# A change to a kernel

A Trainium2 kernel in raw Bass. Each change is traced through the code before it is run; then its result is given, and at the end why.

## The inputs

The reference program's inputs, by name, type and shape:

~~~text
x: float32 [8, 128, 256]
ctx_2048: float32 [8, 128, 256]
L0_attn_wq: float32 [256, 2048]
L0_attn_wk: float32 [256, 2048]
L0_attn_wv: float32 [256, 2048]
L0_attn_conv_q: float32 [4, 2048]
L0_attn_conv_k: float32 [4, 2048]
L0_attn_conv_v: float32 [4, 2048]
L0_attn_wfa: float32 [256, 128]
L0_attn_wfb: float32 [128, 16]
L0_attn_wb: float32 [256, 16]
L0_attn_wga: float32 [256, 128]
L0_attn_wgb: float32 [128, 2048]
L0_attn_a_log: float32 [16]
L0_attn_dt_bias: float32 [16]
L0_attn_o_norm_w: float32 [128]
L0_attn_wo: float32 [2048, 256]
L0_attn_ln1_w: float32 [256]
L0_attn_ln2_w: float32 [256]
L0_attn_w_gate: float32 [256, 1024]
L0_attn_w_up: float32 [256, 1024]
L0_attn_w_down: float32 [1024, 256]
L0_xattn_gamma: float32 []
L0_ffn_w_router: float32 [64, 256]
L0_ffn_w_gate: float32 [64, 256, 192]
L0_ffn_w_up: float32 [64, 256, 192]
L0_ffn_w_down: float32 [64, 192, 256]
L0_ffn_w_sh_gate: float32 [256, 192]
L0_ffn_w_sh_up: float32 [256, 192]
L0_ffn_w_sh_down: float32 [192, 256]
~~~

## The kernel

This version passes the check below. Parts that the changes do not touch are left out, as marked.

~~~python
from contextlib import ExitStack
import concourse.bass as bass
from concourse import mybir
ACT = mybir.ActivationFunctionType
ALU = mybir.AluOpType
F32 = mybir.dt.float32
BF16 = mybir.dt.bfloat16
F16 = mybir.dt.float16
U32 = mybir.dt.uint32
AX_X = mybir.AxisListType.X
P = 128
B = 8
D = 256
KD = D // P
TOK = B * P
H = 16
HALF = TOK // 2
I1 = 1024
NI = I1 // P
XH = 8
XD = P // XH
# ... lines 22 to 27 stand in the diff
GRP = P // C
NG = E // GRP
RING = 7
XG = 4
QB = 32
NQ = P // QB
LOGQ = 5
# ... lines 35 to 41 stand in the diff
HT_CONV, HT_G, HT_SB, HT = 0, 12, 12 + B, 12 + 2 * B
def constant_table(np):
    r = np.arange(P)[:, None]
    c = np.arange(P)[None, :]
    j = np.arange(QB)[None, :]
    t = np.zeros((P, NCONST), np.float32)
    def put(name, v):
        a, b = CONST[name]
        t[:, a:b] = v
    put("ident", r == c)
    put("incl", r <= c)
    put("strict", r > c)
    put("before", r < c)
    put("ylevel", np.concatenate([(((r % QB) >> (k + 1)) == (j >> (k + 1))) & ((r >> k) % 2 == 1) & ((j >> k) % 2 == 0)
                                  for k in range(1, LOGQ)], axis=1))
    put("identc", (r % QB) == j)
# ... lines 58 to 64 stand in the diff
    if not isinstance(count, int) or count > 0:
        eng.wait_ge(sem, count)
def clear_semaphores(nc, sems):
# ... lines 68 to 78 left out
class Room:
    def __init__(self, arena, start):
        self.arena, self.at = arena, start
    def take(self, *shape):
        n = 1
        for s in shape:
            n *= s
        v = self.arena[:, self.at:self.at + n]
        self.at += n
        assert self.at <= self.arena.shape[1], self.at
        if len(shape) == 2:
            v = v.rearrange("p (a b) -> p a b", b=shape[1])
        elif len(shape) == 3:
            v = v.rearrange("p (a b c) -> p a b c", b=shape[1], c=shape[2])
        elif len(shape) == 4:
            v = v.rearrange("p (a b c d) -> p a b c d", b=shape[1], c=shape[2], d=shape[3])
        return v
def halves(v):
    return v.rearrange("p b t -> p (b t)")
def build_prepare(nc, a, fixed, room, ps):
# ... lines 99 to 112 left out
    sm = room.take(6, B)
    spt, sp1, spr = room.take(2, B, H), room.take(2, B, H), room.take(2, B, H)
    cexp = room.take(4)
    consts, x0, hT, lowg, heads = fixed["consts"], fixed["x0"], fixed["hT"], fixed["lowg"], fixed["heads"]
    def const(name):
        return consts[:, CONST[name][0]:CONST[name][1]]
    hps = ps[:, 0:2 * TOK].rearrange("p (k n) -> p k n", k=KD)
    tps = ps[:, 4 * HALF:4 * HALF + 3 * 64].rearrange("p (j r) -> p j r", j=3)
# ... lines 121 to 124 left out
    with ExitStack() as ctx:
        def sem(name):
            made.append(ctx.enter_context(nc.semaphore(name)))
            return made[-1]
# ... lines 129 to 221 left out
        def _(pe):
            pe.wait_ge(c_in, 16)
            pe.wait_ge(w_in, W_ALL)
            ident = const("ident")
# ... lines 226 to 247 left out
def build_delta(nc, a, fixed, room, ps, wo, wo_in):
    consts, hT, lowg, heads, o_all = fixed["consts"], fixed["hT"], fixed["lowg"], fixed["heads"], fixed["o_all"]
# ... lines 250 to 253 left out
    def const(name):
        return consts[:, CONST[name][0]:CONST[name][1]]
# ... lines 256 to 261 left out
    ident, incl = const("ident"), const("incl")
# ... lines 263 to 274 left out
    rest = room.take(B, P)
# ... lines 276 to 296 left out
    def bank(v, n):
        return v[:, n * HB:(n + 1) * HB, :]
# ... lines 299 to 301 left out
    with ExitStack() as ctx:
        def sem(name):
            made.append(ctx.enter_context(nc.semaphore(name)))
            return made[-1]
# ... lines 306 to 344 left out
            def body(h, par, front, middle, solve, tail):
                f, s = h + 1, h - 1
                if front and more(f + 1):
                    sp.wait_ge(kproj_done, f + 1)
                    sp.nop(nofuse=True)
                    load(wk, "wk", f + 1, wk_in)
                    sp.wait_ge(qproj_done, f + 1)
                    sp.nop(nofuse=True)
                    load(wq, "wq", f + 1, wq_in)
                if middle and more(h + 1):
                    sp.wait_ge(vproj_done, h + 1)
                    sp.nop(nofuse=True)
                    load(wv, "wv", h + 1, wv_in)
                if solve and more(s + 1):
                    sp.wait_ge(gproj_done, s + 1)
                    sp.nop(nofuse=True)
                    load_gate(s + 1)
# ... lines 362 to 368 left out
        def _(pe):
# ... lines 370 to 383 left out
            def tiles(dst, lhs, rhs):
                for b in range(B):
                    for q in range(NQ):
                        s = slice(q * QB, (q + 1) * QB)
                        last = nc.tensor.matmul(dst[s, b, :], lhs[s, b, :], rhs[s, b, :], start=True, stop=True,
                                                tile_position=(q * QB, q * QB))
                return last
            def pairs(dst, dq, lhs, rhs, lq):
                for b in range(B):
                    for q in (0, 2):
                        i, o = slice((lq + q) * QB, (lq + q + 1) * QB), slice((dq + q) * QB, (dq + q + 1) * QB)
                        last = nc.tensor.matmul(dst[o, b, :], lhs[i, b, :], rhs[i, b, :], start=True, stop=True,
                                                tile_position=((lq + q) * QB, (dq + q) * QB))
                return last
            def body(h, par, front, middle, solve, tail):
# ... lines 399 to 488 left out
                def some(n):
# ... lines 490 to 896 left out
                    nc.gpsimd.tensor_tensor(gm, dec, over_b(const("before"), P), ALU.mult).then_inc(strict_made, 1)
# ... lines 898 to 911 left out
def build_mlp(nc, a, fixed, room, ps, wo, wo_in):
    consts, x0, o_all, x1 = fixed["consts"], fixed["x0"], fixed["o_all"], fixed["x1"]
    ident = consts[:, CONST["ident"][0]:CONST["ident"][1]]
# ... lines 915 to 923 left out
    sg = [room.take(TOK) for _ in range(2)]
    ln2 = room.take(KD)
    ms, rms = room.take(B), room.take(B)
    tmp = room.take(B)
    with ExitStack() as ctx:
        def sem(name):
            return ctx.enter_context(nc.semaphore(name))
# ... lines 931 to 933 left out
        gate_done, up_done, sg_made, m_made = sem("gate_done"), sem("up_done"), sem("sg_made"), sem("m_made")
# ... lines 935 to 987 left out
        def _(dve):
            for b in range(B):
                if b % 2 == 0:
                    dve.wait_ge(oproj_done, b // 2 + 1)
                nc.vector.tensor_tensor(xa[:, b, :], x0[:, b, :], tok_cols(b), ALU.add).then_inc(xa_made, 1)
# ... lines 993 to 995 left out
            for c in range(NI):
                dve.wait_ge(sg_made, c + 1)
                dve.wait_ge(up_done, c + 1)
                nc.vector.tensor_tensor(mT[:, c, :], sg[c % 2], up_ps(c), ALU.mult).then_inc(m_made, 1)
# ... lines 1000 to 1005 left out
        def _(act):
# ... lines 1007 to 1013 left out
            for k in range(KD):
                nc.scalar.activation(h2T[:, k, :], hps[:, k, :], ACT.Copy, scale=ln2[:, k:k + 1]).then_inc(h2T_made, 1)
            for c in range(NI):
                act.wait_ge(gate_done, c + 1)
                if c >= 2:
                    act.wait_ge(m_made, c - 1)
                nc.scalar.activation(sg[c % 2], gate_ps(c), ACT.Silu).then_inc(sg_made, 1)
        @block.gpsimd
        def _(pool):
            pool.wait_ge(ms_made, B)
            nc.gpsimd.tensor_scalar(tmp, ms, 1.0 / D, 1e-6, ALU.mult, ALU.add).then_inc(pool_step, 1)
            pool.wait_ge(pool_step, 1)
            nc.gpsimd.tensor_tensor(rms, tmp, fixed["mhalf"].broadcast_to([P, B]), ALU.pow).then_inc(rms_made, 1)
            pool.wait_ge(x_in, 48)
            nc.gpsimd.tensor_tensor(xr, xr, xa, ALU.add).then_inc(xr_made, 1)
def layernorm_stats(nc, dve, pool_like, x, stats, mv, done, step):
    for b in range(B):
        nc.vector.bn_stats(stats[:, b, :], x[:, b, :]).then_inc(step, 1)
    for b in range(B):
        dve.wait_ge(step, b + 1)
        nc.vector.bn_aggr(mv[:, b, :], stats[:, b, :]).then_inc(done, 1)
def gate_up_loads(sp, a, ring, g, slot, arrived):
    wgu = ring["wgu"][slot]
    for j, name in enumerate(("e_gate", "e_up")):
        sp.dma_start(wgu[:, j].rearrange("p e k n -> p e (k n)"),
                     a[name].rearrange("(g e) (p k) n -> g p e (k n)", e=GRP, k=KD)[g]).then_inc(arrived, 16)
def down_load(sp, a, ring, g, slot, arrived):
    wd = ring["wd"][slot]
# ... lines 1042 to 1048 stand in the diff
    NJ = XH // 2
    yq = room.take(B, D)
    stats, mv = room.take(B, 6), room.take(B, 2)
# ... lines 1052 to 1054 left out
    cb = fixed["ctx"]
    cm = [room.take(XH, D) for _ in range(2)]
    cT = [room.take(2, XH, XD + 1) for _ in range(2)]
# ... lines 1058 to 1064 stand in the diff
        return ps[:, i * HALF:(i + 1) * HALF]
    res_ps = bank(4)[:, 0:2 * XH * (XD + 1)].rearrange("p (q h c) -> p q h c", q=2, h=XH)
    cT_ps = bank(5)[:, 0:2 * P].rearrange("p (l h c) -> p l h c", l=2, h=XH)
    rT_ps = bank(6)[:, 0:D]
    NU = NJ * 2
    with ExitStack() as ctx:
        def sem(name):
            return ctx.enter_context(nc.semaphore(name))
        stat_step, stat_made, r_step, r_made, yq_made = sem("xstat_step"), sem("xstat_made"), sem("xr_step"), sem("xr_made"), sem("yq_made")
        gam_in, cb_in, yb_made, cm_made = sem("gam_in"), [sem("ctx_first_in"), sem("ctx_rest_in")], sem("yb_made"), sem("cm_made")
# ... lines 1075 to 1081 stand in the diff
        def sequences(eng, body):
            body(0, 0, False)
            body(1, 1, False)
# ... lines 1085 to 1090 left out
        def _(sp):
            sp.dma_start(gam, a["gamma"].partition_broadcast(P)).then_inc(gam_in, 16)
            rows = a["ctx"].rearrange("b p l -> p b l")
            sp.dma_start(cb[:, 0:2, :], rows[:, 0:2, :]).then_inc(cb_in[0], 16)
            sp.dma_start(cb[:, 2:B, :], rows[:, 2:B, :]).then_inc(cb_in[1], 16)
# ... lines 1096 to 1109 stand in the diff
            nc.gpsimd.tensor_scalar(r1, mv[:, :, 1], 1e-5, None, ALU.add).then_inc(r_step, 1)
            pool.wait_ge(r_step, 1)
            nc.gpsimd.tensor_tensor(r2, r1, mhalf.broadcast_to([P, B]), ALU.pow).then_inc(r_step, 1)
            pool.wait_ge(r_step, 2)
            nc.gpsimd.tensor_scalar(r3, r2, XD ** -0.5, None, ALU.mult).then_inc(r_made, 1)
            def body(b, par):
                if not (isinstance(b, int) and b < 2):
                    pool.wait_ge(s_done, NU * b - NU)
                pool.wait_ge(yq_made, B)
                pool.nop(nofuse=True)
                nc.gpsimd.tensor_copy(yb[par], yq[:, b, :]).then_inc(yb_made, 1)
                pool.wait_ge(ctx_in(b), 16)
                pool.nop(nofuse=True)
                for n in range(2):
                    hs = slice(n * XH // 2, (n + 1) * XH // 2)
                    nc.gpsimd.tensor_tensor(cm[par][:, hs, :], cb[:, b, :].unsqueeze(1).broadcast_to([P, XH // 2, D]),
                                            headmask[:, hs].unsqueeze(2).broadcast_to([P, XH // 2, D]), ALU.mult).then_inc(cm_made, 1)
# ... lines 1127 to 1173 left out
            def body(b, par, last_one):
                for un in range(NU):
                    transposes(b, un)
                    if un + 2 < NU:
                        scores(b, par, un + 2)
                    elif not last_one:
                        if un + 2 == NU:
                            start(b + 1, 1 - par)
                        scores(b + 1, 1 - par, un + 2 - NU)
                    if un:
                        values(b, par, un - 1)
                    elif not (isinstance(b, int) and b == 0):
                        values(b - 1, 1 - par, NU - 1)
                    if un == 1 and not (isinstance(b, int) and b == 0):
                        result_T(b - 1)
                    if un == NU // 2 and not last_one:
                        ctx_T(b + 1, 1 - par)
# ... lines 1191 to 1199 left out
        def _(dve):
# ... lines 1201 to 1222 left out
            def divide(b):
                dve.wait_ge(res_done, NU * b + NU)
                need(dve, rT_done, b)
                nc.vector.reciprocal(rec, res_ps[:, :, :, XD:XD + 1]).then_inc(rec_made, 1)
                dve.wait_ge(rec_made, b + 1)
                nc.vector.tensor_tensor(ret, res_ps[:, :, :, 0:XD], rec.broadcast_to([P, 2, XH, XD]), ALU.mult).then_inc(ret_made, 1)
            def add(b):
                dve.wait_ge(rT_done, b + 1)
                nc.vector.scalar_tensor_tensor(x1[:, b, :], rT_ps, gam, x1[:, b, :], ALU.mult, ALU.add).then_inc(x2_made, 1)
            def body(b, par, last_one):
                started = not (isinstance(b, int) and b == 0)
                for un in range(NU):
                    copy_T(b, un)
                    if un + 2 < NU:
                        maxima(b, un + 2)
                    elif not last_one:
                        maxima(b + 1, un + 2 - NU)
                    if un == 0 and started:
                        divide(b - 1)
                    if un == 2 and started:
                        add(b - 1)
                    if un == NU // 2 and not last_one:
                        copy_ctx(b + 1, 1 - par)
# ... lines 1246 to 1253 left out
            def body(b, par):
                for un in range(NU):
                    act.wait_ge(max_made, NU * b + un + 1)
                    need(act, pT_done, NU * b + un - 1)
                    for o in range(2):
                        last = nc.scalar.activation(pr[un % 2][:, o, :], bank(un % 2)[:, o * D:(o + 1) * D], ACT.Exp,
                                                    bias=nmax[:, un % 2, o:o + 1])
                    last.then_inc(exp_made, 1)
# ... lines 1262 to 1265 left out
                body(i * 2 + 1, 1)
def build_route(nc, a, fixed, room, ps, scratch):
    consts, x2, mhalf = fixed["consts"], fixed["x1"], fixed["mhalf"]
# ... lines 1269 to 1320 stand in the diff
            for k in range(KD):
                last = nc.tensor.transpose(wps[:, k, :], wr[0:E, k * P:(k + 1) * P], ident[0:E, 0:E])
            last.then_inc(wrT_done, 1)
            for b in range(B):
                pe.wait_ge(xf_made, b + 1)
                for k in range(KD):
                    last = nc.tensor.transpose(hps[:, k, b * P:(b + 1) * P], xf[:, b, k * P:(k + 1) * P], ident)
            last.then_inc(xfT_done, 1)
            pe.wait_ge(wrT_made, 1)
            pe.wait_ge(xfT_made, KD)
            for b in range(B):
                for k in range(KD):
# ... lines 1333 to 1347 stand in the diff
                for b2 in range(b + 1):
                    last = nc.tensor.matmul(pps[:, b, :], beforeb if b2 == b else onesb, mb[:, b2, :],
# ... lines 1350 to 1357 stand in the diff
                                            wsd[0:IH, c, :], start=(c == 0), stop=(c == 1))
            last.then_inc(sh_done, 1)
        @block.scalar
        def _(act):
            nc.scalar.activation(onesb, const("ones"), ACT.Copy).then_inc(cvt, 1)
            nc.scalar.activation(beforeb, const("before"), ACT.Copy).then_inc(cvt, 1)
            act.wait_ge(wrT_done, 1)
            nc.scalar.activation(wrT, wps, ACT.Copy).then_inc(wrT_made, 1)
            act.wait_ge(xfT_done, 1)
            for k in range(KD):
# ... lines 1368 to 1373 stand in the diff
                    act.wait_ge(sh_m_made, 1)
                nc.scalar.activation(ssg[0:IH], ps[0:IH, 0:TOK], ACT.Silu).then_inc(sh_sg_made, 1)
        @block.vector
        def _(dve):
            n = [0]
            def then(ins):
                n[0] += 1
                ins.then_inc(step, 1)
                dve.wait_ge(step, n[0])
            layernorm_stats(nc, dve, None, x2, stats, mv, stat_made, stat_step)
            dve.wait_ge(r_step, 2)
            for b in range(B):
                nc.vector.tensor_scalar(xf[:, b, :], x2[:, b, :], mv[:, b, 0:1], r2[:, b:b + 1],
                                        ALU.subtract, ALU.mult).then_inc(xf_made, 1)
            dve.wait_ge(lg_done, 1)
            then(nc.vector.tensor_copy(lg, lps))
            for b in range(B):
# ... lines 1391 to 1571 stand in the diff
    "x": "x", "ctx": "ctx_2048", "wq": "L0_attn_wq", "wk": "L0_attn_wk", "wv": "L0_attn_wv", "conv_q": "L0_attn_conv_q",
    "conv_k": "L0_attn_conv_k", "conv_v": "L0_attn_conv_v", "wfa": "L0_attn_wfa", "wfb": "L0_attn_wfb", "wb": "L0_attn_wb",
# ... lines 1574 to 1579 left out
ARENA = 53200
def decoder_kernel(nc, a, out, scratch):
    with ExitStack() as ctx:
        arena = ctx.enter_context(nc.sbuf_tensor("arena", [P, ARENA], F32))
        psum = ctx.enter_context(nc.psum_tensor("psum", [P, 8 * HALF], F32))
        wo_in = ctx.enter_context(nc.semaphore("wo_in"))
        ring_in = [ctx.enter_context(nc.semaphore(f"ring_in{i}")) for i in range(RING)]
        ps = psum[:, :]
        base = Room(arena, 0)
        fixed = {"consts": base.take(NCONST), "mhalf": base.take(1), "onw": base.take(1), "x0": base.take(B, D)}
# ... lines 1590 to 1595 left out
        clear_semaphores(nc, build_prepare(nc, a, fixed, prep, ps))
        fixed["o_all"] = base.take(H, TOK)
        split = (KD + 1) * TOK // D
        wo = [Room(arena, low).take(split, D), Room(arena, ARENA - (H - split) * D).take(H - split, D)]
        clear_semaphores(nc, build_delta(nc, a, fixed, base, ps, wo, wo_in))
        assert base.at <= ARENA - (H - split) * D
        fixed["x1"] = Room(arena, low).take(B, D)
        build_mlp(nc, a, fixed, Room(arena, after_prepare + H * TOK), ps, wo, wo_in)
        rest = Room(arena, low + B * D)
        ring = {"wgu": [], "wd": []}
# ... lines 1606 to 1617 stand in the diff
    import numpy as np
    import concourse.bacc as bacc
    from concourse.bass_utils import run_bass_kernel_spmd
    nc = bacc.Bacc("TRN2", target_bir_lowering=False, num_devices=1)
    arrays, a = {}, {}
    for name, full in NAMES.items():
        v = np.ascontiguousarray(inputs[full])
        if v.ndim == 0:
# ... lines 1626 to 1636 stand in the diff
~~~

## The check

Each version is built for the chip and then run in the instruction-level simulator with its race detector on. The run must end, and the outputs must be finite and agree with the reference within bounds. A version can fail by a data race, a semaphore race, a deadlock, NaN or inf, wrong values, a read of memory that it has not written, or a refusal by the build. The simulator fills memory that was never written with NaN and refuses most reads of bytes that still belong to an earlier tile.

## Change 1, to the kernel above

~~~diff
--- before.py
+++ after.py
@@ -22,6 +22,7 @@
 E = 64
 K4 = 4
 C = 32
+ROW = D + E
 SLOTS = E * C
 I2 = 192
 IH = I2 // 2
@@ -35,7 +36,8 @@
 CONST = {}
 _at = 0
 for _name, _n in (("ident", P), ("incl", P), ("strict", P), ("ylevel", (LOGQ - 1) * QB), ("identc", QB), ("level0", QB),
-                  ("diag", P), ("ones", P), ("iota", E), ("before", P), ("headmask", XH)):
+                  ("diag", P), ("ones", P), ("iota", E), ("before", P), ("headmask", XH),
+                  ("ranks", C), ("place", 1), ("batch", B), ("quarter", GRP)):
     CONST[_name] = (_at, _at + _n)
     _at += _n
 NCONST = _at
@@ -58,7 +60,11 @@
     put("level0", ((r % QB) // 2 == j // 2) & (j % 2 == 1) & (r % 2 == 0))
     put("diag", r // QB == c // QB)
     put("ones", 1.0)
-    put("iota", np.arange(E)[None, :])
+    put("iota", np.arange(E).reshape(NG, GRP).T.reshape(1, E))
+    put("ranks", np.arange(C)[None, :])
+    put("place", r + 1)
+    put("batch", np.arange(B)[None, :])
+    put("quarter", r // C == np.arange(GRP)[None, :])
     put("headmask", r // XD == np.arange(XH)[None, :])
     return t
 def need(eng, sem, count):
@@ -1042,7 +1048,7 @@
     sp.dma_start(wd[0:IH].rearrange("p e c n -> p e (c n)"),
                  a["e_down"].rearrange("(g e) (p c) n -> g p e (c n)", e=GRP, c=2)[g]).then_inc(arrived, 16)
 LOADS = 3 * 16
-def build_cross(nc, a, fixed, room, ps, ring, ring_in, scratch):
+def build_cross(nc, a, fixed, room, ps, ring, ring_in):
     consts, x1, mhalf = fixed["consts"], fixed["x1"], fixed["mhalf"]
     ident = consts[:, CONST["ident"][0]:CONST["ident"][1]]
     headmask = consts[:, CONST["headmask"][0]:CONST["headmask"][1]]
@@ -1058,7 +1064,6 @@
     pr = [room.take(2, D) for _ in range(2)]
     prT = [room.take(2, 2, P) for _ in range(2)]
     nmax = room.take(2, 2)
-    zeros = room.take(D)
     ret = room.take(2, XH, XD)
     rec = room.take(2, XH, 1)
     def bank(i):
@@ -1075,7 +1080,6 @@
         cT_done, cT_made, ones_made = sem("cT_done"), sem("cT_made"), sem("cT_ones_made")
         s_done, max_made, exp_made, pT_done, pT_made, res_done = sem("score_done"), sem("max_made"), sem("xexp_made"), sem("pT_done"), sem("pT_made"), sem("res_done")
         rec_made, ret_made, rT_done, x2_made = sem("rec_made"), sem("ret_made"), sem("rT_done"), sem("x2_made")
-        zeros_made, zeros_out = sem("zeros_made"), sem("zeros_out")
         block = ctx.enter_context(nc.Block())
         def ctx_in(b):
             return cb_in[0] if isinstance(b, int) and b < 2 else cb_in[1]
@@ -1096,14 +1100,8 @@
             for g in range(RING):
                 gate_up_loads(sp, a, ring, g, g, ring_in[g])
                 down_load(sp, a, ring, g, g, ring_in[g])
-            sp.wait_ge(zeros_made, 1)
-            sp.dma_start(scratch["rows"].rearrange("(g p) d -> p g d", p=P),
-                         zeros.unsqueeze(1).broadcast_to([P, SLOTS // P, D])).then_inc(zeros_out, 16)
-            sp.dma_start(scratch["results"][SLOTS:SLOTS + 1], zeros[0:1]).then_inc(zeros_out, 16)
-            sp.wait_ge(zeros_out, 32)
         @block.gpsimd
         def _(pool):
-            nc.gpsimd.memset(zeros, 0.0).then_inc(zeros_made, 1)
             for par in range(2):
                 nc.gpsimd.memset(cT[par][:, :, :, XD:XD + 1], 1.0).then_inc(ones_made, 1)
             pool.wait_ge(stat_made, B)
@@ -1269,52 +1267,68 @@
     def const(name):
         return consts[:, CONST[name][0]:CONST[name][1]]
     ident = const("ident")
+    idf32, idx = fixed["idf"], fixed["idx"]
+    xfT = fixed["xfT"]
     xf = room.take(B, D)
-    xfT = fixed["xfT"]
-    wr = room.take(D)
     wrT = room.take(KD, E)
     stats, mv = room.take(B, 6), room.take(B, 2)
     r1, r2 = room.take(B), room.take(B)
     lg = room.take(B, E)
     top = room.take(B, 8)
-    idx = room.take(B, 8).bitcast(U32)
-    idf = room.take(B, K4)
+    choice = room.take(B, 8).bitcast(U32)
+    cf = room.take(B, K4)
     ex = room.take(B, K4)
     sm = room.take(B, 1)
-    oh = [room.take(B, E) for _ in range(K4)]
-    tmp = [room.take(B, E) for _ in range(2)]
-    m2 = tmp
+    wfull = room.take(B, E)
+    oh = [room.take(B, E // 2).bitcast(BF16) for _ in range(K4)]
+    m2 = [room.take(B, E // 2).bitcast(BF16) for _ in range(2)]
     mb = room.take(B, E // 2).bitcast(BF16)
     onesb = room.take(P // 2).bitcast(BF16)
     beforeb = room.take(P // 2).bitcast(BF16)
+    tmp = [room.take(B, E) for _ in range(2)]
+    mf = tmp[0]
+    wr = tmp[1].rearrange("p b e -> p (b e)")[:, 0:D]
     pos = room.take(K4, B)
-    val, sl, sf = room.take(K4, B), room.take(K4, B), room.take(K4, B)
-    wtok, slots = fixed["wtok"], fixed["slots"]
+    ohp = [room.take(B, C // 2).bitcast(BF16) for _ in range(K4)]
+    both = room.take(2, TOK)
+    who = [both.rearrange("p c n -> p (c n)")[:, j * B * E:(j + 1) * B * E].bitcast(BF16).rearrange("p (f n) -> p f n", f=2)
+           for j in range(K4)]
     wsg = room.take(KD, I2)
     wsu = room.take(KD, I2)
     wsd = room.take(2, D)
     ssg = room.take(TOK)
-    smT = room.take(2, TOK)
+    smT = both
     with ExitStack() as ctx:
         def sem(name):
             return ctx.enter_context(nc.semaphore(name))
         wr_in, stat_step, stat_made, r_step, xf_made = sem("wr_in"), sem("rstat_step"), sem("rstat_made"), sem("rr_step"), sem("xf_made")
         wrT_done, wrT_made, xfT_done, xfT_made, lg_done = sem("wrT_done"), sem("wrT_made"), sem("xfT_done"), sem("xfT_made"), sem("lg_done")
-        step, ex_in, ex_made, m_made, pos_done, slots_made = sem("route_step"), sem("ex_in"), sem("rexp_made"), sem("choice_made"), sem("pos_done"), sem("slots_made")
+        step, ex_in, ex_made, m_made, pos_done = sem("route_step"), sem("ex_in"), sem("rexp_made"), sem("choice_made"), sem("pos_done")
+        oh_made, who_made, ohp_made, table_done, wfull_made = sem("one_hot_made"), sem("who_made"), sem("ohp_made"), sem("table_done"), sem("wfull_made")
         rows_out, cvt, ws_in = sem("rows_out"), sem("bf16_made"), sem("ws_in")
-        sh_gate_done, sh_up_done, sh_sg_made, sh_m_made, sh_done, base_made = (
-            sem("sh_gate_done"), sem("sh_up_done"), sem("sh_sg_made"), sem("sh_m_made"), sem("sh_done"), sem("base_made"))
+        sh_gate_done, sh_up_done, sh_sg_made, sh_m_made, sh_done = (
+            sem("sh_gate_done"), sem("sh_up_done"), sem("sh_sg_made"), sem("sh_m_made"), sem("sh_done"))
+        idx_made, wexp_in, wexp_made = sem("idx_made"), sem("wexp_in"), sem("wexp_made")
         block = ctx.enter_context(nc.Block())
         hps = ps[:, 0:2 * TOK].rearrange("p (k n) -> p k n", k=KD)
         wps = ps[:, 4 * HALF:4 * HALF + KD * E].rearrange("p (k e) -> p k e", k=KD)
         lps = ps[:, 5 * HALF:6 * HALF].rearrange("p (b e) -> p b e", b=B)
         pps = ps[:, 6 * HALF:7 * HALF].rearrange("p (b e) -> p b e", b=B)
+        tps = ps[:, 7 * HALF:7 * HALF + 2 * NG].rearrange("p (f g) -> p f g", f=2)
+        rows = scratch["rows"][1:TOK + 1].rearrange("(b t) c -> t b c", t=P)
         @block.sync
         def _(sp):
             sp.dma_start(wr[0:E], a["w_router"]).then_inc(wr_in, 16)
             for dst, name in ((wsg, "sh_gate"), (wsu, "sh_up")):
                 sp.dma_start(dst, a[name].rearrange("(k p) n -> p k n", p=P)).then_inc(ws_in, 16)
             sp.dma_start(wsd[0:IH], a["sh_down"].rearrange("(c p) n -> p c n", p=IH)).then_inc(ws_in, 16)
+            sp.dma_start(scratch["rows"][0:1], a["tokens"][TOK:TOK + ROW].rearrange("(o c) -> o c", o=1)).then_inc(rows_out, 16)
+            sp.wait_ge(xf_made, B)
+            sp.dma_start(rows[:, :, 0:D], xf).then_inc(rows_out, 16)
+            sp.wait_ge(wfull_made, 1)
+            with nc.allow_non_contiguous_dma(reason="64 weights per token"):
+                sp.dma_start(rows[:, :, D:ROW], wfull).then_inc(rows_out, 16)
+            sp.wait_ge(rows_out, 48)
         @block.tensor
         def _(pe):
             pe.wait_ge(wr_in, 16)
@@ -1333,15 +1347,15 @@
                     last = nc.tensor.matmul(lps[:, b, :], xfT[:, k, b * P:(b + 1) * P], wrT[:, k, :],
                                             start=(k == 0), stop=(k == KD - 1))
             last.then_inc(lg_done, 1)
-            def shared(c):
-                for w, dst, done in ((wsg, ps[:, 0:TOK], sh_gate_done), (wsu, ps[:, TOK:2 * TOK], sh_up_done)):
-                    for n in range(2):
-                        for k in range(KD):
-                            last = nc.tensor.matmul(dst[0:IH, n * HALF:(n + 1) * HALF], w[:, k, c * IH:(c + 1) * IH],
-                                                    xfT[:, k, n * HALF:(n + 1) * HALF], start=(k == 0), stop=(k == KD - 1))
-                    last.then_inc(done, 1)
+            def shared(c, w, dst, done):
+                for n in range(2):
+                    for k in range(KD):
+                        last = nc.tensor.matmul(dst[0:IH, n * HALF:(n + 1) * HALF], w[:, k, c * IH:(c + 1) * IH],
+                                                xfT[:, k, n * HALF:(n + 1) * HALF], start=(k == 0), stop=(k == KD - 1))
+                last.then_inc(done, 1)
             pe.wait_ge(ws_in, 48)
-            shared(0)
+            shared(0, wsg, ps[:, 0:TOK], sh_gate_done)
+            shared(0, wsu, ps[:, TOK:2 * TOK], sh_up_done)
             pe.wait_ge(m_made, 1)
             pe.wait_ge(cvt, 2)
             for b in range(B):
@@ -1350,8 +1364,20 @@
                                             start=(b2 == 0), stop=(b2 == b))
             last.then_inc(pos_done, 1)
             pe.wait_ge(sh_m_made, 1)
-            shared(1)
+            shared(1, wsg, ps[:, 0:TOK], sh_gate_done)
+            pe.wait_ge(who_made, K4)
+            for j in range(K4):
+                pe.wait_ge(ohp_made, j + 1)
+                for b in range(B):
+                    for q in range(GRP):
+                        first, final = j == 0 and b == 0, j == K4 - 1 and b == B - 1
+                        last = nc.tensor.matmul(tps[q * C:(q + 1) * C], ohp[j][:, b, :],
+                                                who[j].rearrange("p f (b q g) -> p f b q g", b=B, q=GRP)[:, :, b, q, :],
+                                                start=first, stop=final, tile_position=(0, q * C))
+            last.then_inc(table_done, 1)
+            shared(1, wsu, ps[:, TOK:2 * TOK], sh_up_done)
             pe.wait_ge(sh_m_made, 2)
+            pe.wait_ge(idx_made, 2)
             for b in range(B):
                 for c in range(2):
                     last = nc.tensor.matmul(ps[:, 2 * TOK + b * D:2 * TOK + (b + 1) * D], smT[0:IH, c, b * P:(b + 1) * P],
@@ -1368,6 +1394,8 @@
                 nc.scalar.activation(xfT[:, k, :], hps[:, k, :], ACT.Copy).then_inc(xfT_made, 1)
             act.wait_ge(ex_in, 1)
             nc.scalar.activation(ex, ex, ACT.Exp).then_inc(ex_made, 1)
+            act.wait_ge(wexp_in, 1)
+            nc.scalar.activation(wfull, wfull, ACT.Exp).then_inc(wexp_made, 1)
             for c in range(2):
                 act.wait_ge(sh_gate_done, c + 1)
                 if c:
@@ -1391,181 +1419,222 @@
                 last = nc.vector.max(top[:, b, :], lg[:, b, :])
             then(last)
             for b in range(B):
-                last = nc.vector.max_index(idx[:, b, :], top[:, b, :], lg[:, b, :])
+                last = nc.vector.max_index(choice[:, b, :], top[:, b, :], lg[:, b, :])
             then(last)
             nc.vector.tensor_tensor(ex, top[:, :, 0:K4], top[:, :, 0:1].broadcast_to([P, B, K4]), ALU.subtract).then_inc(ex_in, 1)
-            then(nc.vector.tensor_copy(idf, idx[:, :, 0:K4]))
+            then(nc.vector.tensor_copy(cf, choice[:, :, 0:K4]))
             for j in range(K4):
                 last = nc.vector.tensor_tensor(oh[j], const("iota").unsqueeze(1).broadcast_to([P, B, E]),
-                                               idf[:, :, j:j + 1].broadcast_to([P, B, E]), ALU.is_equal)
-            then(last)
+                                               cf[:, :, j:j + 1].broadcast_to([P, B, E]), ALU.is_equal)
+            last.then_inc(oh_made, 1)
+            dve.wait_ge(oh_made, 1)
             nc.vector.tensor_tensor(m2[0], oh[0], oh[1], ALU.add)
             then(nc.vector.tensor_tensor(m2[1], oh[2], oh[3], ALU.add))
             nc.vector.tensor_tensor(mb, m2[0], m2[1], ALU.add).then_inc(m_made, 1)
-            dve.wait_ge(ex_made, 1)
-            then(nc.vector.tensor_reduce(sm.rearrange("p b o -> p (b o)"), ex, AX_X, ALU.add))
-            then(nc.vector.reciprocal(sm, sm))
-            nc.vector.tensor_tensor(wtok, ex, sm.broadcast_to([P, B, K4]), ALU.mult)
+            for j in range(K4):
+                nc.vector.tensor_scalar(who[j][:, 0, :], oh[j].rearrange("p b e -> p (b e)"), const("place"), None, ALU.mult)
+                nc.vector.tensor_tensor(who[j][:, 1, :].rearrange("p (b e) -> p b e", b=B), oh[j],
+                                        const("batch").unsqueeze(2).broadcast_to([P, B, E]), ALU.mult).then_inc(who_made, 1)
             dve.wait_ge(pos_done, 1)
             for j in range(K4):
                 then(nc.vector.tensor_tensor(tmp[j % 2], oh[j], pps, ALU.mult))
                 then(nc.vector.tensor_reduce(pos[:, j, :], tmp[j % 2], AX_X, ALU.add))
-            nc.vector.tensor_scalar(val, pos, float(C), None, ALU.is_lt)
-            then(nc.vector.scalar_tensor_tensor(sl, idf.rearrange("p b j -> p j b"), float(C), pos, ALU.mult, ALU.add))
-            then(nc.vector.scalar_tensor_tensor(sf, sl, float(-SLOTS), val, ALU.add, ALU.mult))
-            nc.vector.tensor_scalar(slots, sf, float(SLOTS), None, ALU.add).then_inc(slots_made, 1)
+                nc.vector.tensor_tensor(ohp[j], const("ranks").unsqueeze(1).broadcast_to([P, B, C]),
+                                        pos[:, j, :].unsqueeze(2).broadcast_to([P, B, C]), ALU.is_equal).then_inc(ohp_made, 1)
+            nc.vector.tensor_tensor(wfull, lg, top[:, :, 0:1].broadcast_to([P, B, E]), ALU.min)
+            nc.vector.tensor_tensor(mf, m2[0], m2[1], ALU.add)
+            dve.wait_ge(ex_made, 1)
+            then(nc.vector.tensor_reduce(sm.rearrange("p b o -> p (b o)"), ex, AX_X, ALU.add))
+            nc.vector.tensor_tensor(wfull, wfull, top[:, :, 0:1].broadcast_to([P, B, E]), ALU.subtract).then_inc(wexp_in, 1)
+            then(nc.vector.reciprocal(sm, sm))
+            dve.wait_ge(wexp_made, 1)
+            then(nc.vector.tensor_tensor(mf, mf, wfull, ALU.mult))
+            nc.vector.tensor_tensor(wfull, mf, sm.broadcast_to([P, B, E]), ALU.mult).then_inc(wfull_made, 1)
+            dve.wait_ge(table_done, 1)
+            nc.vector.tensor_copy(idf32, tps[:, 0, :]).then_inc(idx_made, 1)
+            dve.wait_ge(idx_made, 1)
+            nc.vector.scalar_tensor_tensor(idf32, tps[:, 1, :], float(P), idf32, ALU.mult, ALU.add).then_inc(idx_made, 1)
+            dve.wait_ge(idx_made, 2)
+            nc.vector.tensor_copy(idx, idf32)
             for c in range(2):
                 dve.wait_ge(sh_sg_made, c + 1)
                 dve.wait_ge(sh_up_done, c + 1)
                 nc.vector.tensor_tensor(smT[0:IH, c, :], ssg[0:IH], ps[0:IH, TOK:2 * TOK], ALU.mult).then_inc(sh_m_made, 1)
             dve.wait_ge(sh_done, 1)
             nc.vector.tensor_tensor(x2.rearrange("p b d -> p (b d)"), x2.rearrange("p b d -> p (b d)"),
-                                    ps[:, 2 * TOK:4 * TOK], ALU.add).then_inc(base_made, 1)
+                                    ps[:, 2 * TOK:4 * TOK], ALU.add)
         @block.gpsimd
         def _(pool):
             pool.wait_ge(stat_made, B)
             nc.gpsimd.tensor_scalar(r1, mv[:, :, 1], 1e-5, None, ALU.add).then_inc(r_step, 1)
             pool.wait_ge(r_step, 1)
             nc.gpsimd.tensor_tensor(r2, r1, mhalf.broadcast_to([P, B]), ALU.pow).then_inc(r_step, 1)
-            pool.wait_ge(slots_made, 1)
-            for b in range(B):
-                for j in range(K4):
-                    nc.gpsimd.indirect_dma_start(
-                        scratch["rows"], bass.IndirectOffsetOnAxis(slots[:, j, b:b + 1], 0), xf[:, b, :], None,
-                        bounds_check=SLOTS - 1, oob_is_err=False).then_inc(rows_out, 16)
-            pool.wait_ge(rows_out, 16 * B * K4)
 def build_experts(nc, a, fixed, room, ps, scratch, ring, ring_in, out):
-    consts, x2, xfT, wtok, slots = fixed["consts"], fixed["x1"], fixed["xfT"], fixed["wtok"], fixed["slots"]
+    consts, x2, idf32, idx = fixed["consts"], fixed["x1"], fixed["idf"], fixed["idx"]
     ident = consts[:, CONST["ident"][0]:CONST["ident"][1]]
-    xg = room.take(NG, D)
+    quarter = consts[:, CONST["quarter"][0]:CONST["quarter"][1]]
+    PARTS = 3
+    tokens = room.take(TOK)
+    xg = room.take(NG, ROW)
     xT = [room.take(KD, P) for _ in range(2)]
     sg = [room.take(I2) for _ in range(2)]
     gu = [room.take(I2) for _ in range(2)]
     guT = [room.take(2, P) for _ in range(2)]
-    y = [room.take(D) for _ in range(2)]
-    yg = [room.take(K4, D) for _ in range(4)]
-    acc = [fixed["acc"], x2]
+    yw, yr = [room.take(D) for _ in range(2)], [room.take(D) for _ in range(2)]
+    yp = [room.take(PARTS, D // 2).bitcast(BF16) for _ in range(2)]
+    back = [room.take(TOK // 2).bitcast(BF16) for _ in range(2)]
+    wsel = [room.take(GRP) for _ in range(2)]
+    wslot = room.take(NG)
+    total = fixed["acc"]
     def bank(i):
         return ps[:, i * HALF:(i + 1) * HALF]
+    acc = ps[:, 4 * HALF:8 * HALF].rearrange("p (b d) -> p b d", b=B)
     with ExitStack() as ctx:
         def sem(name):
             return ctx.enter_context(nc.semaphore(name))
-        xg_in = [sem(f"xg_in{i}") for i in range(NG // XG)]
+        xg_in = [sem(f"xg_in{i}") for i in range(NG)]
         xT_done, xT_made, gu_done, sg_made, gu_made = sem("xT_done"), sem("xT_made"), sem("gu_done"), sem("esg_made"), sem("gu_made")
-        guT_done, guT_made, y_done, y_made = sem("guT_done"), sem("guT_made"), sem("y_done"), sem("y_made")
-        y_out = [sem(f"y_out{i}") for i in range(2)]
-        yg_in = [sem(f"yg_in{i}") for i in range(4)]
-        acc_step, out_done = sem("acc_step"), sem("out_done")
+        guT_done, guT_made, y_done = sem("guT_done"), sem("guT_made"), sem("y_done")
+        wsel_made, w_made, yw_made, y1_made, yr_made, y2_made, y3_made = (
+            sem("wsel_made"), sem("w_made"), sem("yw_made"), sem("y1_made"), sem("yr_made"), sem("y2_made"), sem("y3_made"))
+        tokens_in, back_made, acc_done, total_made, out_done = (
+            sem("tokens_in"), sem("back_made"), sem("acc_done"), sem("total_made"), sem("out_done"))
         block = ctx.enter_context(nc.Block())
-        def groups(body):
-            for g in range(-1, NG):
-                body(g, g >= 0, g + 1 < NG)
         @block.sync
         def _(sp):
-            rows = scratch["rows"].rearrange("(q g p) d -> q p g d", p=P, g=XG)
-            for q in range(NG // XG):
-                sp.dma_start(xg[:, q * XG:(q + 1) * XG, :], rows[q]).then_inc(xg_in[q], 16)
+            sp.dma_start(tokens, a["tokens"][0:TOK].partition_broadcast(P)).then_inc(tokens_in, 16)
             for g in range(RING, NG):
                 slot = g % RING
                 sp.wait_ge(gu_done, g - RING + 1)
-                sp.nop(nofuse=True)
                 gate_up_loads(sp, a, ring, g, slot, ring_in[slot])
                 sp.wait_ge(y_done, g - RING + 1)
-                sp.nop(nofuse=True)
                 down_load(sp, a, ring, g, slot, ring_in[slot])
         @block.tensor
         def _(pe):
-            def body(g, back, front):
-                f, s, fs = g + 1, g % RING, (g + 1) % RING
-                par, fpar = g % 2, (g + 1) % 2
-                if front:
-                    pe.wait_ge(xg_in[f // XG], 16)
-                    need(pe, xT_made, f - 1)
+            def tokens_T(g):
+                pe.wait_ge(xg_in[g], 16)
+                need(pe, xT_made, g)
+                for k in range(KD):
+                    last = nc.tensor.transpose(bank(0)[:, k * P:(k + 1) * P],
+                                               xg[:, g, 0:D].rearrange("p (c k) -> p k c", k=KD)[:, k, :], ident)
+                last.then_inc(xT_done, 1)
+            def gate_up(g):
+                s = g % RING
+                pe.wait_ge(xT_made, g + 1)
+                pe.wait_ge(ring_in[s], LOADS * turn(g, RING))
+                need(pe, gu_made, g)
+                for e in range(GRP):
                     for k in range(KD):
-                        last = nc.tensor.transpose(bank(fpar)[:, k * P:(k + 1) * P],
-                                                   xg[:, f, :].rearrange("p (c k) -> p k c", k=KD)[:, k, :], ident)
-                    last.then_inc(xT_done, 1)
-                if back:
-                    pe.wait_ge(gu_made, g + 1)
+                        last = nc.tensor.matmul(bank(1)[e * C:(e + 1) * C, 0:2 * I2].rearrange("p (j n) -> p j n", j=2),
+                                                xT[g % 2][:, k, e * C:(e + 1) * C], ring["wgu"][s][:, :, e, k, :],
+                                                start=(k == 0), stop=(k == KD - 1))
+                last.then_inc(gu_done, 1)
+            def hidden_T(g):
+                pe.wait_ge(gu_made, g + 1)
+                need(pe, guT_made, g)
+                for c in range(2):
+                    last = nc.tensor.transpose(bank(2)[0:IH, c * P:(c + 1) * P],
+                                               gu[g % 2].rearrange("p (i c) -> p c i", c=2)[:, c, :], ident)
+                last.then_inc(guT_done, 1)
+            def down(g):
+                s = g % RING
+                pe.wait_ge(guT_made, g + 1)
+                need(pe, yw_made, g)
+                need(pe, y1_made, g)
+                for e in range(GRP):
                     for c in range(2):
-                        last = nc.tensor.transpose(bank(4 + par)[0:IH, c * P:(c + 1) * P],
-                                                   gu[par].rearrange("p (i c) -> p c i", c=2)[:, c, :], ident)
-                    last.then_inc(guT_done, 1)
-                if front:
-                    pe.wait_ge(xT_made, f + 1)
-                    pe.wait_ge(ring_in[fs], LOADS * turn(f, RING))
-                    need(pe, gu_made, f - 1)
-                    for e in range(GRP):
-                        for k in range(KD):
-                            last = nc.tensor.matmul(bank(2 + fpar)[e * C:(e + 1) * C, 0:2 * I2].rearrange("p (j n) -> p j n", j=2),
-                                                    xT[fpar][:, k, e * C:(e + 1) * C], ring["wgu"][fs][:, :, e, k, :], start=(k == 0), stop=(k == KD - 1))
-                    last.then_inc(gu_done, 1)
-                if back:
-                    pe.wait_ge(guT_made, g + 1)
-                    need(pe, y_made, g)
-                    for e in range(GRP):
-                        for c in range(2):
-                            last = nc.tensor.matmul(bank(6 + par)[e * C:(e + 1) * C, 0:D], guT[par][0:IH, c, e * C:(e + 1) * C],
-                                                    ring["wd"][s][0:IH, e, c, :], start=(c == 0), stop=(c == 1))
-                    last.then_inc(y_done, 1)
-            groups(body)
+                        last = nc.tensor.matmul(bank(3)[e * C:(e + 1) * C, 0:D], guT[g % 2][0:IH, c, e * C:(e + 1) * C],
+                                                ring["wd"][s][0:IH, e, c, :], start=(c == 0), stop=(c == 1))
+                last.then_inc(y_done, 1)
+            def combine(g, some):
+                if some[0] == 0:
+                    pe.wait_ge(back_made, g + 1)
+                    pe.wait_ge(y3_made, g + 1)
+                for b in some:
+                    for p in range(PARTS):
+                        last = nc.tensor.matmul(acc[:, b, :], back[g % 2][:, b * P:(b + 1) * P], yp[g % 2][:, p, :],
+                                                start=(g == 0 and p == 0 and b % 2 == 0), stop=(g == NG - 1 and p == PARTS - 1))
+                if some[-1] == B - 1:
+                    last.then_inc(acc_done, 1)
+            tokens_T(0)
+            gate_up(0)
+            for g in range(NG):
+                if g + 1 < NG:
+                    tokens_T(g + 1)
+                if g:
+                    combine(g - 1, (0, 1, 2))
+                hidden_T(g)
+                if g + 1 < NG:
+                    gate_up(g + 1)
+                down(g)
+                if g:
+                    combine(g - 1, (3, 4, 5, 6, 7))
+            combine(NG - 1, tuple(range(B)))
         @block.scalar
         def _(act):
-            def body(g, back, front):
-                f = g + 1
-                par, fpar = g % 2, (g + 1) % 2
-                if front:
-                    act.wait_ge(gu_done, f + 1)
-                    need(act, gu_made, f - 1)
-                    nc.scalar.activation(sg[fpar], bank(2 + fpar)[:, 0:I2], ACT.Silu).then_inc(sg_made, 1)
-                if back:
-                    act.wait_ge(y_done, g + 1)
-                    if not (isinstance(g, int) and g < 2):
-                        act.wait_ge(y_out[par], 16 * turn(g, 2) - 16)
-                    nc.scalar.activation(y[par], bank(6 + par)[:, 0:D], ACT.Copy).then_inc(y_made, 1)
-                    act.wait_ge(y_made, g + 1)
-                    act.dma_start(scratch["results"][0:SLOTS].rearrange("(g p) d -> g p d", p=P)[g], y[par]).then_inc(y_out[par], 16)
-            groups(body)
-            for b in range(B):
-                act.wait_ge(acc_step, K4 * (b + 1))
-                act.dma_start(out[b], acc[(K4 - 1) % 2][:, b, :]).then_inc(out_done, 16)
-            act.wait_ge(out_done, 16 * B)
+            def gate(g):
+                act.wait_ge(gu_done, g + 1)
+                need(act, gu_made, g - 1)
+                nc.scalar.activation(sg[g % 2], bank(1)[:, 0:I2], ACT.Silu).then_inc(sg_made, 1)
+            gate(0)
+            for g in range(NG):
+                if g + 1 < NG:
+                    gate(g + 1)
+                act.wait_ge(y_done, g + 1)
+                act.wait_ge(w_made, g + 1)
+                need(act, y3_made, g - 1)
+                nc.scalar.activation(yw[g % 2], bank(3)[:, 0:D], ACT.Copy, scale=wslot[:, g:g + 1]).then_inc(yw_made, 1)
+                need(act, acc_done, g - 1)
+                nc.scalar.activation(yp[g % 2][:, 0, :], bank(3)[:, 0:D], ACT.Copy, scale=wslot[:, g:g + 1]).then_inc(y1_made, 1)
+                act.wait_ge(yr_made, g + 1)
+                nc.scalar.activation(yp[g % 2][:, 1, :], yr[g % 2], ACT.Copy).then_inc(y2_made, 1)
+            for b in range(0, B, 2):
+                act.wait_ge(total_made, b // 2 + 1)
+                act.dma_start(out.rearrange("b t d -> t b d")[:, b:b + 2, :], total[:, b:b + 2, :]).then_inc(out_done, 16)
+            act.wait_ge(out_done, 16 * (B // 2))
         @block.vector
         def _(dve):
-            def body(g, back, front):
-                f = g + 1
-                par, fpar = g % 2, (g + 1) % 2
-                if front:
-                    dve.wait_ge(xT_done, f + 1)
-                    need(dve, gu_done, f - 1)
-                    nc.vector.tensor_copy(xT[fpar].rearrange("p k c -> p (k c)"), bank(fpar)[:, 0:D]).then_inc(xT_made, 1)
-                if back:
-                    dve.wait_ge(guT_done, g + 1)
-                    nc.vector.tensor_copy(guT[par][0:IH].rearrange("p c n -> p (c n)"), bank(4 + par)[0:IH, 0:2 * P]).then_inc(guT_made, 1)
-                if front:
-                    dve.wait_ge(sg_made, f + 1)
-                    need(dve, guT_done, f - 1)
-                    nc.vector.tensor_tensor(gu[fpar], sg[fpar], bank(2 + fpar)[:, I2:2 * I2], ALU.mult).then_inc(gu_made, 1)
-            groups(body)
-            for b in range(B):
-                dve.wait_ge(yg_in[b % 4], 16 * K4 * (b // 4 + 1))
-                for j in range(K4):
-                    if j:
-                        dve.wait_ge(acc_step, K4 * b + j)
-                    nc.vector.scalar_tensor_tensor(acc[j % 2][:, b, :],
-                                                   yg[b % 4][:, j, :], wtok[:, b, j:j + 1], acc[(j + 1) % 2][:, b, :],
-                                                   ALU.mult, ALU.add).then_inc(acc_step, 1)
+            def token_copy(g):
+                dve.wait_ge(xT_done, g + 1)
+                need(dve, gu_done, g - 1)
+                nc.vector.tensor_copy(xT[g % 2].rearrange("p k c -> p (k c)"), bank(0)[:, 0:D]).then_inc(xT_made, 1)
+            def weights(g):
+                nc.vector.tensor_tensor(wsel[g % 2], xg[:, g, D + GRP * g:D + GRP * (g + 1)], quarter, ALU.mult).then_inc(wsel_made, 1)
+                dve.wait_ge(wsel_made, g + 1)
+                nc.vector.tensor_reduce(wslot[:, g:g + 1], wsel[g % 2], AX_X, ALU.add).then_inc(w_made, 1)
+            def hidden(g):
+                dve.wait_ge(sg_made, g + 1)
+                need(dve, guT_done, g - 1)
+                nc.vector.tensor_tensor(gu[g % 2], sg[g % 2], bank(1)[:, I2:2 * I2], ALU.mult).then_inc(gu_made, 1)
+            token_copy(0)
+            weights(0)
+            hidden(0)
+            dve.wait_ge(tokens_in, 16)
+            for g in range(NG):
+                if g + 1 < NG:
+                    token_copy(g + 1)
+                    weights(g + 1)
+                dve.wait_ge(guT_done, g + 1)
+                need(dve, y_done, g - 1)
+                nc.vector.tensor_copy(guT[g % 2][0:IH].rearrange("p c n -> p (c n)"), bank(2)[0:IH, 0:2 * P]).then_inc(guT_made, 1)
+                need(dve, acc_done, g - 1)
+                nc.vector.tensor_scalar(back[g % 2], tokens, idf32[:, g:g + 1], None, ALU.is_equal).then_inc(back_made, 1)
+                if g + 1 < NG:
+                    hidden(g + 1)
+                dve.wait_ge(yw_made, g + 1)
+                dve.wait_ge(y1_made, g + 1)
+                need(dve, y2_made, g - 1)
+                nc.vector.tensor_tensor(yr[g % 2], yw[g % 2], yp[g % 2][:, 0, :], ALU.subtract).then_inc(yr_made, 1)
+                dve.wait_ge(y2_made, g + 1)
+                nc.vector.tensor_tensor(yp[g % 2][:, 2, :], yr[g % 2], yp[g % 2][:, 1, :], ALU.subtract).then_inc(y3_made, 1)
+            dve.wait_ge(acc_done, NG)
+            for b in range(0, B, 2):
+                nc.vector.tensor_tensor(total[:, b:b + 2, :], x2[:, b:b + 2, :], acc[:, b:b + 2, :], ALU.add).then_inc(total_made, 1)
         @block.gpsimd
         def _(pool):
-            for par in range(2):
-                pool.wait_ge(y_out[par], 16 * (NG // 2))
-            for b in range(B):
-                if b >= 4:
-                    pool.wait_ge(acc_step, K4 * (b - 3))
-                for j in range(K4):
-                    nc.gpsimd.indirect_dma_start(yg[b % 4][:, j, :], None, scratch["results"],
-                                                 bass.IndirectOffsetOnAxis(slots[:, j, b:b + 1], 0),
-                                                 bounds_check=SLOTS, oob_is_err=True).then_inc(yg_in[b % 4], 16)
+            for g in range(NG):
+                nc.gpsimd.indirect_dma_start(xg[:, g, :], None, scratch["rows"], bass.IndirectOffsetOnAxis(idx[:, g:g + 1], 0),
+                                             bounds_check=TOK, oob_is_err=True).then_inc(xg_in[g], 16)
 def turn(g, n):
     return g // n + 1
 NAMES = {
@@ -1606,12 +1675,12 @@
         for _ in range(RING):
             ring["wgu"].append(rest.take(2, GRP, KD, I2))
             ring["wd"].append(rest.take(GRP, 2, D))
-        fixed["wtok"] = rest.take(B, K4)
-        fixed["slots"] = rest.take(K4, B).bitcast(U32)
+        fixed["idf"] = rest.take(NG)
+        fixed["idx"] = rest.take(NG).bitcast(U32)
         fixed["xfT"] = Room(arena, low - B * D).take(KD, TOK)
         fixed["acc"] = Room(arena, low - B * D).take(B, D)
         fixed["ctx"] = Room(arena, low - B * D).take(B, D)
-        build_cross(nc, a, fixed, Room(arena, rest.at), ps, ring, ring_in, scratch)
+        build_cross(nc, a, fixed, Room(arena, rest.at), ps, ring, ring_in)
         build_route(nc, a, fixed, Room(arena, rest.at), ps, scratch)
         build_experts(nc, a, fixed, Room(arena, rest.at), ps, scratch, ring, ring_in, out)
 def kernel(**inputs):
@@ -1626,11 +1695,11 @@
             v = v.reshape(1)
         arrays["in_" + name] = v
     arrays["in_consts"] = constant_table(np)
+    arrays["in_tokens"] = np.concatenate([np.arange(1, TOK + 1), np.zeros(ROW)]).astype(np.float32)
     for key, v in arrays.items():
         a[key[3:]] = nc.dram_tensor(key, v.shape, mybir.dt.from_np(v.dtype), kind="ExternalInput").ap()
     out = nc.dram_tensor("out", (B, P, D), F32, kind="ExternalOutput").ap()
-    scratch = {"rows": nc.dram_tensor("rows", (SLOTS, D), F32, kind="Internal").ap(),
-               "results": nc.dram_tensor("results", (SLOTS + 1, D), F32, kind="Internal").ap()}
+    scratch = {"rows": nc.dram_tensor("rows", (TOK + 1, ROW), F32, kind="Internal").ap()}
     decoder_kernel(nc, a, out, scratch)
     got = run_bass_kernel_spmd(nc, [arrays], core_ids=[0])
     return got.results[0]["out"]
~~~

### Trace

1. The diff, hunk by hunk.
 - Constants: `ROW = D + E` = 320. `iota` is permuted. `ranks`, `place`, `batch` and `quarter` are added (32+1+8+4 = 45 columns).
 - `build_cross`: `zeros`, its two semaphores, the scratch clears and `sp.wait_ge(zeros_out, 32)` go.
 - `build_route` buffers: `wfull`, bf16 `oh`/`m2`, `ohp` and `both` come in. `who` and `smT` alias `both`; `mf` is `tmp[0]`; `wr` lies in `tmp[1]`. New semaphores are `oh_made`, `who_made`, `ohp_made`, `table_done`, `wfull_made`, `idx_made`, `wexp_in`, `wexp_made`. `tps` is in bank 7.
 - Route sync: three DMAs into `scratch["rows"]`, counted on `rows_out`.
 - Route PE: `shared` is split by operand; table matmuls go between the gate and up halves of c = 1; a wait on `idx_made` is added.
 - Route ACT: a second Exp, on `wfull`.
 - Route DVE: `who`, `ohp`, weights and index conversion all come before the `smT` loop.
 - Route Pool: the scatter goes.
 - Experts: one gather per group, per-slot weights, combination by matmul into banks 4 to 7.
 - Host: `in_tokens`, and `rows` of shape (1025, 320).

2. Space in route, in floats. Removed: `wr` 256, val/sl/sf 96, and `oh` goes from 2048 to 1024. Added: `wfull` 512, `m2` 512, `ohp` 4·8·16 = 512. Net growth is 160. Experts: before 4096+512+384+384+512+512+4096 = 10496; after 1024+5120+512+384+384+512+512+512+768+1024+8+16 = 10776, growth 280. Cross drops 256. The start `low` is in left-out lines, so no total can be formed, and the growth is small.

3. Do the cross removals leave a wait unmet? `zeros_made` and `zeros_out` disappear together with all their printed waits. `ones_made` keeps its own increments. This closes.

4. Who writes `rows` before the gather? Row 0 comes from `a["tokens"][TOK:TOK + ROW]`, which is 320 zeros of an array 1024+320 long. Columns 0:256 of rows 1 to 1024 come from `xf` after `xf_made` ≥ 8; columns 256:320 come from `wfull` after `wfull_made`. The three DMAs give 48, and `sp.wait_ge(rows_out, 48)` is the full sum, as the Trainium skill's DMA page requires. The regions are disjoint. This closes.

5. Alias `wr` in `tmp[1]`. The first write of `tmp[1]` is at j = 1, after `dve.wait_ge(pos_done, 1)`. PE's transposes of `wr` precede `wrT_done`, and the logits need `wrT_made`. DVE has already waited for `lg_done`. The alias is ordered.

6. Alias `who`/`smT`. Each `who[j]` covers 512 floats = 1024 bf16 = 2·512, and four of them fill the 2048 floats of `both`. The first `smT` write must follow the table matmuls' reads of `who`. `dve.wait_ge(table_done, 1)` stands before the `smT` loop and provides that order. It also makes the `smT` loop depend on PE, so PE's program has to be followed.

7. PE in route, in order:
 - `shared(0, wsg...)` and `shared(0, wsu...)` give `sh_gate_done` = 1 and `sh_up_done` = 1.
 - `pe.wait_ge(m_made, 1)`, met by DVE's `mb`; `pe.wait_ge(cvt, 2)`, met by ACT's two copies. The prefix matmuls then give `pos_done` = 1.
 - `pe.wait_ge(sh_m_made, 1)`, the kept context line.
 - Only after that come `shared(1, wsg...)`, `pe.wait_ge(who_made, K4)`, the 4·8·4 table matmuls, and `last.then_inc(table_done, 1)`.

8. DVE in route, in order:
 - `oh_made` = 1, `m_made` = 1, and four increments of `who_made`, none blocked on PE past the logits.
 - After `pos_done`: four rounds give `ohp_made` = 4.
 - `ex_made` = 1: ACT's first Exp follows `ex_in`. Then `wexp_in` = 1, ACT's second Exp, `wexp_made` = 1, and `wfull_made` = 1.
 - `dve.wait_ge(table_done, 1)`.
 - Then the `idx` work, and only then the c loop whose product ends `.then_inc(sh_m_made, 1)`.

9. Can anything else raise `sh_m_made` to 1? Its only increment is the `smT` product in the c loop. ACT and PE only wait on it. Can anything else raise `table_done`? Only the last table matmul. At this point `sh_m_made` = 0 and `table_done` = 0. PE stands at `pe.wait_ge(sh_m_made, 1)` and DVE at `dve.wait_ge(table_done, 1)`. Each increment lies behind the other engine's wait, so both wait for ever.

10. Could ACT or another engine break the cycle? ACT passes `sh_gate_done` ≥ 1, makes `ssg` and `sh_sg_made` = 1, then waits at c = 1 for `sh_gate_done` ≥ 2, which sits behind PE's block. Pool has finished its two rstd steps. Sync finishes at 48. Nothing breaks it.

11. Could a race be met before the stop? `m2[0]` and `m2[1]` are covered by `then` on the second. The in-place subtract on `wfull` comes after a `then` wait that follows its `min`. `mf` is written after the waited reduce of `tmp[0]`. `pos` is waited before `ohp`. `tps` is not yet written. No unordered pair is found in the part that runs.

12. Values, briefly. `iota` at position q·16+g holds 4g+q, so `oh`, `m2` and `mf` are in permuted order. `wfull` comes from `lg`, whose printed path from `w_router` is in natural order. `mf * wfull` therefore pairs mask position 1 (expert 4) with the weight of expert 1, and experts read `D + GRP * g` in natural order. That would give wrong weights, but only in a run that ends.

13. Operands for the build. The table matmul has bf16 on both sides, K = 128, output partitions 32q with `tile_position=(0, q * C)`. Its right side splits 512 as 8·4·16 and outputs 2·16 columns, as `tps` does. In experts, `back` and `yp` are both bf16, and `start` falls on even b only, one clear per bank of two batches. No refusal appears.

14. Weighing. The cycle of step 9 holds on every schedule and lies in route, before any output exists. The permuted mask of step 12 would show only in finished outputs, so it ranks second. The forecast is a hang: PE waits on `sh_m_made` while DVE waits on `table_done`.

Verdict before the run: it deadlocks (chance of passing: 2 in 100).

### Result

The version deadlocked.

~~~text
DeadlockException: Deadlock detected!
simulate(): machine quiescent with 24 timeline(s) still parked — deadlock:
  Core 0: PE waits for DVE, DVE waits for PE.
  The program has branches, so an instruction said to be still to come may never run.
  Core 0: PE is stuck at I-14625 (Matmult, kernel.py:1353): sh_m_made (Sem112) is 0 and must be >= 1. DVE I-14919 (TensorTensor, kernel.py:1462) would add 1, but comes 4 instructions after I-14912, where DVE is stuck; 1 more instruction would add to it.
  Core 0: DVE is stuck at I-14912 (TensorCopy, kernel.py:1454): table_done (Sem120) is 0 and must be >= 1. PE I-14761 (Matmult, kernel.py:1374) would add 1, but comes
~~~

## Why change 1 failed

Another version passed the same check. Against the failing version:

~~~diff
--- before.py
+++ after.py
@@ -1363,8 +1363,6 @@
                     last = nc.tensor.matmul(pps[:, b, :], beforeb if b2 == b else onesb, mb[:, b2, :],
                                             start=(b2 == 0), stop=(b2 == b))
             last.then_inc(pos_done, 1)
-            pe.wait_ge(sh_m_made, 1)
-            shared(1, wsg, ps[:, 0:TOK], sh_gate_done)
             pe.wait_ge(who_made, K4)
             for j in range(K4):
                 pe.wait_ge(ohp_made, j + 1)
@@ -1375,6 +1373,9 @@
                                                 who[j].rearrange("p f (b q g) -> p f b q g", b=B, q=GRP)[:, :, b, q, :],
                                                 start=first, stop=final, tile_position=(0, q * C))
             last.then_inc(table_done, 1)
+            pe.wait_ge(sh_sg_made, 1)
+            shared(1, wsg, ps[:, 0:TOK], sh_gate_done)
+            pe.wait_ge(sh_m_made, 1)
             shared(1, wsu, ps[:, TOK:2 * TOK], sh_up_done)
             pe.wait_ge(sh_m_made, 2)
             pe.wait_ge(idx_made, 2)
@@ -1442,7 +1443,8 @@
                 nc.vector.tensor_tensor(ohp[j], const("ranks").unsqueeze(1).broadcast_to([P, B, C]),
                                         pos[:, j, :].unsqueeze(2).broadcast_to([P, B, C]), ALU.is_equal).then_inc(ohp_made, 1)
             nc.vector.tensor_tensor(wfull, lg, top[:, :, 0:1].broadcast_to([P, B, E]), ALU.min)
-            nc.vector.tensor_tensor(mf, m2[0], m2[1], ALU.add)
+            nc.vector.tensor_tensor(mf.rearrange("p b (g r) -> p b r g", r=GRP), m2[0].rearrange("p b (r g) -> p b r g", r=GRP),
+                                    m2[1].rearrange("p b (r g) -> p b r g", r=GRP), ALU.add)
             dve.wait_ge(ex_made, 1)
             then(nc.vector.tensor_reduce(sm.rearrange("p b o -> p (b o)"), ex, AX_X, ALU.add))
             nc.vector.tensor_tensor(wfull, wfull, top[:, :, 0:1].broadcast_to([P, B, E]), ALU.subtract).then_inc(wexp_in, 1)
@@ -1553,7 +1555,7 @@
                 for b in some:
                     for p in range(PARTS):
                         last = nc.tensor.matmul(acc[:, b, :], back[g % 2][:, b * P:(b + 1) * P], yp[g % 2][:, p, :],
-                                                start=(g == 0 and p == 0 and b % 2 == 0), stop=(g == NG - 1 and p == PARTS - 1))
+                                                start=(g == 0 and p == 0 and b % 2 == 0), stop=(g == NG - 1 and p == PARTS - 1 and b % 2 == 1))
                 if some[-1] == B - 1:
                     last.then_inc(acc_done, 1)
             tokens_T(0)
~~~

PE and DVE each wait for an increment that stands behind the other's wait.

In `build_route`, PE passes `last.then_inc(pos_done, 1)` and stops at the kept line `pe.wait_ge(sh_m_made, 1)`. The change puts the table matmuls, and with them `last.then_inc(table_done, 1)`, after that line. On DVE it puts `dve.wait_ge(table_done, 1)` before the c loop, whose product is the only source of `sh_m_made`. Both semaphores stay 0. The message names the same pair: PE at I-14625, DVE at I-14912.

The PE wait also stood in the first passing kernel. There DVE reached the `smT` loop after `pos_done` with no later wait on PE's work behind it.

The repair removes the early wait and gate half, runs the table matmuls first, and then has `pe.wait_ge(sh_sg_made, 1)` for the gate bank and `pe.wait_ge(sh_m_made, 1)` before the up half. `table_done` no longer depends on `sh_m_made`, so this cures the cycle.

The deciding rule, two engine streams with unsatisfiable waits, comes from the code and the message. A chip would hang too: the Trainium skill's page on debugging hangs lists an unsatisfiable set of semaphore waits as a cause. On a chip: not run.

The trace in hindsight. The forecast was right. Step 9 decided it, resting on the engine orders in steps 7 and 8; the message confirms both values of 0 and both waits. The second fault, in step 12, holds by the code: position 1 of the permuted mask is expert 4, while `wfull` there is expert 1. The deadlock run ended before any output could be compared, and the passing version lacks it, since `mf` is rearranged to natural order. Step 13 examined `start` in `combine` but not `stop`, which the passing version alters; the result leaves that open. Step 2 formed no space total because `low` is in left-out lines; the program reached the simulator, so the build accepted the space and the operands.

To carry over. When a change moves an engine's work behind an existing semaphore wait and adds a wait for that work on another engine, list both engines' waits and increments in order and check that the two increments do not both stand behind the wait for the other.
